# A change to a kernel

A Trainium2 kernel in raw Bass for eight cores. Each change is traced through the code before it is run; then its result is given, and at the end why.

## The inputs

The reference program's inputs, by name, type and shape, before any split over the cores:

~~~text
L0_attn_x: float32 [4, 4096, 1024]
L0_attn_ln1_w: float32 [1024]
L0_attn_ln1_b: float32 [1024]
L0_attn_qkv_w: float32 [3072, 1024]
L0_attn_qkv_b: float32 [3072]
L0_attn_proj_w: float32 [1024, 1024]
L0_attn_proj_b: float32 [1024]
L0_attn_ln2_w: float32 [1024]
L0_attn_ln2_b: float32 [1024]
L0_attn_fc1_w: float32 [4096, 1024]
L0_attn_fc1_b: float32 [4096]
L0_attn_fc2_w: float32 [1024, 4096]
L0_attn_fc2_b: float32 [1024]
L0_ffn_w1: float32 [8, 1024, 512]
L0_ffn_b1: float32 [8, 512]
L0_ffn_w2: float32 [8, 512, 1024]
L0_ffn_b2: float32 [8, 1024]
L0_ffn_centroids: float32 [8, 1024]
L0_ffn_w_route: float32 [8, 1024]
L0_c: float32 [4, 1024]
L0_wmod: float32 [1024, 6144]
~~~

## The kernel

This version passes the check below. Parts that the changes do not touch are left out, as marked.

~~~python
import numpy as np
import ml_dtypes
import concourse.bass as bass
import concourse.mybir as mybir
from concourse.bass_utils import run_bass_kernel_spmd
F32 = mybir.dt.float32
BF16 = mybir.dt.bfloat16
I32 = mybir.dt.int32
U32 = mybir.dt.uint32
AF = mybir.ActivationFunctionType
ALU = mybir.AluOpType
AX = mybir.AxisListType
ts = bass.ts
D = 1024
NT = 16
HEADS = 16
WIN = 384
DFF = 4096
NEXP = 8
DEXP = 512
EPS = 1e-5
QSCALE = 0.125
PARTS = (11, 5)
SLOTS = (29, 17)
NSTEP = NT * 8
def plan():
# ... lines 27 to 31 left out
    for t in range(NT):
        g, r = divmod(t, 4)
        G = g + 1
# ... lines 35 to 95 left out
ON_ACT = ("K", "Q", "V", "Z", "HV")
PLAN = plan()
UNITS = [u for s in range(-1, NSTEP + 1) for u in PLAN[s]]
assert len(set(UNITS)) == len(UNITS)
INDEX = {u: i for i, u in enumerate(UNITS)}
NTH = {}
# ... lines 102 to 124 left out
ROOT = roots()
STEP = {}
# ... lines 127 to 129 left out
def order():
    lead = SLOTS[0] - SLOTS[1]
    out = [(0, s) for s in range(lead)]
    for s in range(SLOTS[1]):
        out += [(1, s), (0, lead + s)]
    return out
def part_of(t):
    return 0 if t < PARTS[0] else 1
def place(t):
    return t + 1 if t < PARTS[0] else t - PARTS[0] + 1
ITEMS = order()
class Chain:
    def __init__(self, e, sem):
        self.e, self.sem, self.n = e, sem, 0
    def sig(self, inst):
        inst.then_inc(self.sem, 1)
        self.n += 1
    def wait(self):
        self.e.wait_ge(self.sem, self.n)
def slots_of(t):
    return [x % 8 for x in range(max(t - 1, 0), t + 2)]
def runs_of(t):
    out = []
    for j, s in enumerate(slots_of(t)):
        if out and s == out[-1][1] + out[-1][2]:
            out[-1][2] += 1
        else:
            out.append([j, s, 1])
    return out
def build_program():
    nc = bass.Bass("TRN2", target_bir_lowering=False, detect_race_conditions=False)
    def din(name, shape, dtype=F32):
        return nc.dram_tensor(name, list(shape), dtype, kind="ExternalInput").ap()
    x_in = din("x_in", [(NT + 1) * 128, D])
# ... lines 164 to 183 left out
    def scr(name, shape, dtype=F32):
        return nc.dram_tensor(name, list(shape), dtype, kind="Internal").ap()
    s_h = scr("s_h", [NT, 128, D])
    s_x1 = scr("s_x1", [NT, 128, D])
# ... lines 188 to 191 left out
    s_w1 = scr("s_w1", [NEXP, 128, 8 * DEXP], BF16)
    s_w2 = scr("s_w2", [NEXP, 128, 4 * D], BF16)
    s_mod = scr("s_mod", [1, 4 * D])
    y_out = [nc.dram_tensor(f"y{q}", [(PARTS[q] + 1) * 128, D], F32, kind="ExternalOutput").ap()
             for q in range(2)]
    sem = nc.alloc_semaphore
    def sems(*names):
        return [sem(n) for n in names]
    base = (nc.sbuf_base + 31) & ~31
    top = {"at": base}
    def put(name, shape, dtype, at=None):
        size = int(np.prod(shape[1:])) * (2 if dtype == BF16 else 4)
        if at is None:
            at = (top["at"] + 31) & ~31
            top["at"] = at + size
        assert at % 32 == 0 and at + size <= nc.sbuf_top, (name, at, size)
        return nc.alloc_sbuf_tensor_at(name, list(shape), dtype, offset=at).ap()
    def room(size):
        at = (top["at"] + 31) & ~31
        top["at"] = at + size
        assert top["at"] <= nc.sbuf_top, top
        return at
    KB = 1024
# ... lines 215 to 231 left out
    bst, mv, rs = ({k: [stat[:, 16 * (2 * j + i) + c0:16 * (2 * j + i) + c1] for i in range(2)]
                    for j, k in enumerate("xhys")} for c0, c1 in ((0, 12), (12, 14), (14, 16)))
# ... lines 234 to 256 left out
    F1 = room(64 * KB)
    ms_at, wk_at, wv_at, wq_at = F1, F1 + 16 * KB, F1 + 32 * KB, F1 + 48 * KB
    G1 = room(40 * KB)
    R2 = room(64 * KB)
# ... lines 261 to 299 left out
    banks = [nc.alloc_psum_tensor(f"bank{i}", [128, 512], F32) for i in range(8)]
    def bf(i):
        return banks[i].ap()
    def bb(i):
        return banks[i].bitcast(BF16).ap()
    def c3(ap, n):
        return ap.rearrange("p (c w) -> p c w", c=n)
    dve_ch, act_ch = sems("dve_ch", "act_ch")
# ... lines 308 to 326 left out
    def wait_unit(e, u):
        e.wait_ge(fevA if u[0] in ON_ACT else fevD, NTH[u])
    def wait_bank(e, i):
        if i >= 2:
            wait_unit(e, UNITS[i - 2])
    def sp_att(e):
        e.dma_start(smalls, smalls_in).then_inc(ldsm, 16)
        e.dma_start(ident_bf, ident_bf_in).then_inc(ld0, 16)
        for t in range(3):
            e.dma_start(xh[t], x_in[ts(t, 128), :]).then_inc(ldx[t], 16)
        e.dma_start(ident32, ident32_in).then_inc(ld0, 16)
        e.dma_start(cent, cent_in).then_inc(ld0, 16)
# ... lines 339 to 349 left out
        def prep(tau):
            if tau < NT:
                e.wait_ge(hrdy, tau + 1)
                e.dma_start(s_h[tau, :, :], xh[tau % 3]).then_inc(sth[tau % 3], 16)
            if tau + 3 <= NT:
                e.wait_ge(nrd, tau + 1)
                e.wait_ge(sth[tau % 3], 16 * (tau // 3 + 1))
                e.dma_start(xh[tau % 3], x_in[ts(tau + 3, 128), :]).then_inc(ldx[tau % 3], 16)
        def h_again(t):
            e.wait_ge(sth[t % 3], 16 * (t // 3 + 1))
            if t >= 2:
                e.wait_ge(stx1[t % 2], 16 * (t // 2))
                e.wait_ge(n2rd, t - 1)
            e.dma_start(hre[t % 2], s_h[t, :, :]).then_inc(ldh[t % 2], 16)
# ... lines 364 to 367 left out
        for t in range(NT + 1):
            if t >= 1:
                wait_unit(e, ("P", t - 1, 1))
                e.dma_start(s_x1[t - 1, :, :], hre[(t - 1) % 2]).then_inc(stx1[(t - 1) % 2], 16)
            if 2 <= t <= 9:
                wait_unit(e, ("M", t - 2, 0))
# ... lines 374 to 390 left out
        def cols(w, width, c0, n):
            return bass.AP(w.tensor, c0, [[width, 128], [128 * width, 8], [1, n]])
# ... lines 393 to 400 left out
        def mod_piece(n):
            if n >= 2:
                e.wait_ge(fmm, INDEX[("M", n - 2, 0)] + 1)
            e.dma_start(mst[n % 2], cols(wmod, 6 * D, 2 * D + n * 512, 512)).then_inc(ldmp[n % 2], 16)
        def fc1_block(b):
            e.dma_start(fc1w[:, b], cols(wfc1T, DFF, b * 512, 512)).then_inc(ldf1s[b], 16)
# ... lines 407 to 438 left out
    def pe_unit(e, u):
        kind, a, b = u
        i = INDEX[u]
        F = 6 + i % 2
# ... lines 443 to 523 left out
    def wait_pT(e, s):
        e.wait_ge(pteD if s % 2 == 0 else pteA, s // 2 + 1)
    def pe_ptrans(e, s):
        t = s // 8
        e.wait_ge(exd, 2 * s + 2)
        if s >= 1:
            wait_pT(e, s - 1)
        for x in range(2):
            for j in range(len(slots_of(t))):
                tr = e.transpose(bb(3)[:, ts(3 * x + j, 128)], Pb[s % 2][:, x, ts(j, 128)], ident_bf)
        tr.then_inc(ptm, 1)
# ... lines 535 to 576 left out
    def dve_unit(e, ch, u):
        kind, a, b = u
        i = INDEX[u]
        F = 6 + i % 2
# ... lines 581 to 609 left out
    def dve_stats(e, ch, k, t, X):
        e.bn_stats(bst[k][t % 2][:, 0:6], X[:, 0:512])
        ch.sig(e.bn_stats(bst[k][t % 2][:, 6:12], X[:, 512:1024]))
    def dve_aggr(e, ch, k, t):
        ch.wait()
        e.bn_aggr(mv[k][t % 2], bst[k][t % 2]).then_inc(rqs, 1)
        e.wait_ge(rqs, ROOT[k, t])
    def dve_shift(e, k, t):
        r = rs[k][t % 2]
        e.wait_ge(rqd, ROOT[k, t])
        return e.scalar_tensor_tensor(r[:, 1:2], mv[k][t % 2][:, 0:1], -1.0, r[:, 0:1],
                                      ALU.mult, ALU.mult)
    def pool_root(e, k, t):
        v = rs[k][t % 2][:, 1:2]
        e.wait_ge(rqs, ROOT[k, t])
        e.tensor_scalar(v, mv[k][t % 2][:, 1:2], EPS, None, ALU.add).then_inc(veps, 1)
        e.wait_ge(veps, STEP[k, t])
        e.tensor_tensor(rs[k][t % 2][:, 0:1], v, halves[:, 0:1], ALU.pow).then_inc(rqd, 1)
    def dve_prep(e, ch, tau, piece):
        X = xh[tau % 3]
# ... lines 630 to 650 left out
    def dve_ln2(e, ch, t, piece):
        if piece == 0:
            e.wait_ge(fevD, NTH[("P", t, 1)])
            dve_stats(e, ch, "y", t, hre[t % 2])
        elif piece == 1:
            if t >= 2:
                e.wait_ge(n2rd, t - 1)
            dve_aggr(e, ch, "y", t)
        else:
            dve_shift(e, "y", t).then_inc(n2st, 1)
    def dve_max(e, s):
        w = 128 * len(slots_of(s // 8))
        for x in range(2):
            i = 2 * s + x
            e.wait_ge(scm, i + 1)
            if i >= 8:
                e.wait_ge(exd, i - 7)
            e.tensor_reduce(nm[:, i % 8:i % 8 + 1], bf(i % 3)[:, 0:w], AX.X, ALU.min
                            ).then_inc(mxs, 1)
    def pT_views(s):
        w = 128 * len(slots_of(s // 8))
        return c3(pT[s % 2], 2)[:, :, 0:w], c3(bb(3)[:, 0:768], 2)[:, :, 0:w]
    def dve_ptcopy(e, s):
        e.wait_ge(ptm, s + 1)
        if s >= 2:
            e.wait_ge(avm, s - 1)
        dst, src = pT_views(s)
        e.tensor_copy(dst, src).then_inc(pteD, 1)
    def dve_norm(e, ch, q):
        t, r = divmod(q, 4)
        e.wait_ge(avm, 2 * q + 2)
        av = bf(4 + q % 2)[:, 0:260].rearrange("p (h w) -> p h w", h=4)
        ch.sig(e.reciprocal(rc.rearrange("p (h w) -> p h w", h=4), av[:, :, 64:65]))
        ch.wait()
        if t >= 2:
            e.wait_ge(fmm, INDEX[("A", t - 2, 0)] + 1)
        rb = bass.AP(rc.tensor, rc.offset, [[rc.ap[0][0], 128], [1, 4], [0, 64]])
        e.tensor_tensor(c3(ao[t % 2][:, ts(r, 256)], 4), av[:, :, 0:64], rb, ALU.mult
                        ).then_inc(nrm, 1)
    def dve_att(e, ch):
# ... lines 691 to 697 left out
        e.wait_ge(crepr, 1)
        cb = bass.AP(c_bf.tensor, c_bf.offset, [[c_bf.ap[0][0], 128], [1, 8], [0, 128]])
        e.tensor_copy(crep, cb).then_inc(crepr, 1)
        e.tensor_scalar(qb8, qkvb[:, 0:8], -QSCALE, None, ALU.mult)
        e.wait_ge(ld0, LD0)
        e.tensor_copy(c3(rt_bf, 8)[:, :, 8:16], c3(wr_st, 8))
        e.tensor_copy(fc2b_bf, fc2b32[32:33, :])
        e.tensor_copy(vb_bf, qkvb[:, 16:24]).then_inc(smr, 1)
# ... lines 706 to 709 left out
        for x in range(2):
            op = e.tensor_scalar(rep_c[:, ts(x, 512)], bf(2 + x), 1.0, None, ALU.add)
        op.then_inc(modr, 1)
        e.wait_ge(modr, 1)
# ... lines 714 to 728 left out
        for s in range(NSTEP):
            t, p = divmod(s, 8)
            if s + 1 < NSTEP:
                dve_max(e, s + 1)
            if s >= 1 and (s - 1) % 2 == 0:
                dve_ptcopy(e, s - 1)
            for u in PLAN[s]:
                if u[0] not in ON_ACT:
                    dve_unit(e, ch, u)
            if p < 6 and t + 8 <= NT:
                dve_prep(e, ch, t + 8, p)
            if t >= 1 and p >= 5:
                dve_ln2(e, ch, t - 1, p - 5)
            if p % 2 == 0 and s >= 2:
                dve_norm(e, ch, s // 2 - 1)
        dve_norm(e, ch, NSTEP // 2 - 1)
    def dve_cent(e, ch):
        e.wait_ge(cenr, 1)
        e.engine_nop().then_inc(rqs, 1)
        e.wait_ge(rqd, ROOT["c", 0])
        ch.sig(e.reciprocal(css[:, 1:2], css[:, 1:2]))
        ch.wait()
        e.tensor_scalar(cnorm_bf, cent, css[:, 1:2], None, ALU.mult).then_inc(cenr, 1)
    def act_unit(e, u):
        kind, a, b = u
        i = INDEX[u]
        F = 6 + i % 2
# ... lines 756 to 761 left out
        elif kind == "V" or kind == "HV":
            t, n = (a, b) if kind == "V" else (NT, a)
            dst = vS[:, t % 8, :].rearrange("p (h w) -> p h w", h=HEADS)[:, 8 * n:8 * n + 8, 0:64]
            op = e.activation(dst, c3(bf(F), 8), AF.Copy)
        else:
            for c in range(2):
# ... lines 768 to 773 left out
    def act_n(e, tau):
        e.wait_ge(nst, tau + 1)
        if 4 <= tau < NT:
            e.wait_ge(fmm, INDEX[("T", tau // 4 - 1, 3)] + 1)
        r = rs["h"][tau % 2]
        e.activation(nn[tau % 4] if tau < NT else nnh, xh[tau % 3], AF.Identity,
                     scale=r[:, 0:1], bias=r[:, 1:2]).then_inc(nrd, 1)
    def act_n2(e, t):
        e.wait_ge(n2st, t + 1)
        if t >= 4:
            e.wait_ge(fmm, INDEX[("Z", t // 4 - 1, 3)] + 1)
        r = rs["y"][t % 2]
        e.activation(n2[t % 4], hre[t % 2], AF.Identity, scale=r[:, 0:1], bias=r[:, 1:2]
                     ).then_inc(n2rd, 1)
    def act_softmax(e, s):
        w = 128 * len(slots_of(s // 8))
        if s >= 2:
            e.wait_ge(ptm, s - 1)
        for x in range(2):
            i = 2 * s + x
            e.wait_ge(mxs, i + 1)
            e.activation(Pb[s % 2][:, x, 0:w], bf(i % 3)[:, 0:w], AF.Exp,
                         bias=nm[:, i % 8:i % 8 + 1], scale=-1.0).then_inc(exd, 1)
    def act_ptcopy(e, s):
        e.wait_ge(ptm, s + 1)
        if s >= 2:
            e.wait_ge(avm, s - 1)
        dst, src = pT_views(s)
        e.activation(dst, src, AF.Copy).then_inc(pteA, 1)
    def act_att(e):
        e.wait_ge(ldsm, 16)
# ... lines 805 to 809 left out
        units = [u for u in PLAN[-1] if u[0] in ON_ACT]
        for n, u in enumerate(units):
            act_unit(e, u)
            if n % 5 == 4 and n // 5 < 4:
                act_n(e, 4 + n // 5)
        act_softmax(e, 0)
        for s in range(NSTEP):
            t, p = divmod(s, 8)
            if s >= 1 and (s - 1) % 2 == 1:
                act_ptcopy(e, s - 1)
            if s + 1 < NSTEP:
                act_softmax(e, s + 1)
            for u in PLAN[s]:
                if u[0] in ON_ACT:
                    act_unit(e, u)
            if p == 6 and t + 8 <= NT:
                act_n(e, t + 8)
            if p == 0 and t >= 2:
                act_n2(e, t - 2)
        act_ptcopy(e, NSTEP - 1)
    gT = put("gT", [128, 32, 512], BF16, G1)
    rep_gb = put("rep_gb", [128, D], F32, G1 + 32 * KB)
    gtmp = put("gtmp", [128, D], F32, G1 + 36 * KB)
    fc2w = put("fc2w", [128, 32, D], BF16, R2)
    xr = put("xr", [128, D], F32, R3)
    rep_g = put("rep_g", [128, D], F32, R3 + 4 * KB)
    rep_sb = put("rep_sb", [128, D], F32, R3 + 8 * KB)
    rep_cb = put("rep_cb", [128, D], F32, R3 + 12 * KB)
    h2bf = [put(f"h2bf{i}", [128, D], BF16, R3 + (16 + 2 * i) * KB) for i in range(2)]
    h2T = put("h2T", [128, D], BF16, R3 + 20 * KB)
    x1r = [put(f"x1r{i}", [128, D], F32, R3 + (22 + 4 * i) * KB) for i in range(2)]
    w1_bf = put("w1_bf", [128, NEXP, 8 * DEXP], BF16, F1)
    w2_bf = put("w2_bf", [128, NEXP, 4 * D], BF16, R2)
    yv = [put(f"yv{i}", [128, D], F32, (G1 + 4 * i * KB) if i < 4 else (R3 + (4 * i - 12) * KB))
          for i in range(6)]
    b2_bf = put("b2_bf", [NEXP, D], BF16, G1 + 16 * KB)
    xT = [put("xT0", [128, D], BF16, R3 + 30 * KB), put("xT1", [128, D], BF16, G1 + 18 * KB)]
    trash = put("trash", [128, D], BF16, G1 + 20 * KB)
    hx = [put(f"hx{i}", [128, D], BF16, G1 + k * KB) for i, k in enumerate((36, 38, 22, 24))]
    gX = [put(f"gX{i}", [128, DEXP], BF16, G1 + (26 + i) * KB) for i in range(2)]
    gXT = [put(f"gXT{i}", [128, DEXP], BF16, G1 + (28 + i) * KB) for i in range(2)]
    big = [put(f"big{q}", [128, SLOTS[q] * 8], F32, at) for q, at in
           enumerate((R3 + 30 * KB, G1 + 30 * KB))]
    lrow = [put(f"lrow{q}", [SLOTS[q], 256], F32, at + KB) for q, at in
            enumerate((R3 + 30 * KB, G1 + 30 * KB))]
    RB = 7
    ldf2s = [sem(f"ldf2_{i}") for i in range(8)]
    ldw1 = [sem(f"ldw1_{i}") for i in range(NEXP)]
    ldw2 = [sem(f"ldw2_{i}") for i in range(NEXP)]
    ldrg, ldrs, ldxr, ldgb, ldb1, ldb2 = sems("ldrg", "ldrs", "ldxr", "ldgb", "ldb1", "ldb2")
    ldx1 = sems("ldx1_0", "ldx1_1")
    f1m, gel, f2m, f2e, gready, s2r, h2r, h2sq, h2tr, h2ev, lgm, lge = sems(
        "f1m", "gel", "f2m", "f2e", "gready", "s2r", "h2r", "h2sq", "h2tr", "h2ev", "lgm", "lge")
    mrd, posm, posr, recr, cntm, tblr, eidr, ltm, lstr, ldl, gbr = sems(
        "mrd", "posm", "posr", "recr", "cntm", "tblr", "eidr", "ltm", "lstr", "ldl", "gbr")
    scs = sems("scs0", "scs1")
    sts2 = sems("sts2_0", "sts2_1")
    sth2 = sems("sth2_0", "sth2_1")
    ldhx = [sem(f"ldhx{i}") for i in range(4)]
    adds = [sem(f"adds{i}") for i in range(6)]
    xtr, xte, selr, e1m, gee, gtr, gte, e2m, yev = sems(
        "xtr", "xte", "selr", "e1m", "gee", "gtr", "gte", "e2m", "yev")
    def sp_mlp(e):
        e.wait_ge(stm, 16 * 8)
        e.wait_ge(stx1[1], 16 * 8)
        e.wait_ge(n2rd, NT)
        e.dma_start(rep_g, bass.AP(s_mod.tensor, 0, [[0, 128], [1, D]])).then_inc(ldrg, 16)
        e.wait_ge(stz, 16 * 4)
        e.dma_start(rep_sb, bass.AP(s_mod.tensor, D, [[0, 128], [1, D]])).then_inc(ldrs, 16)
        e.dma_start(rep_cb, bass.AP(s_mod.tensor, 2 * D, [[0, 128], [1, D]])).then_inc(ldrs, 16)
        e.wait_ge(stx1[0], 16 * 8)
        def store_y(t):
            e.wait_ge(s2r, t + 1)
            e.dma_start(y_out[part_of(t)][ts(place(t), 128), :], x1r[t % 2]).then_inc(sts2[t % 2], 16)
        def store_h2(t):
            e.wait_ge(h2r, t + 1)
            e.dma_start(s_h2[part_of(t)][ts(place(t), 128), :], h2bf[t % 2]).then_inc(sth2[t % 2], 16)
        for t in range(NT):
            g, lt = divmod(t, 4)
            if t == 1:
                e.wait_ge(gready, 1)
            if t >= 2:
                store_y(t - 2)
                e.wait_ge(sts2[t % 2], 16 * (t // 2))
            e.dma_start(x1r[t % 2], s_x1[t, :, :]).then_inc(ldx1[t % 2], 16)
            if t >= 1:
                store_h2(t - 1)
            e.dma_start(xr, x_in[ts(t, 128), :]).then_inc(ldxr, 16)
            if lt == 0:
                e.wait_ge(f1m, 32 * (g + 1))
                if g < 3:
                    e.dma_start(zT.rearrange("p c w -> p (c w)"), s_zT[g + 1]).then_inc(ldz, 16)
                else:
                    e.dma_start(rep_gb, bass.AP(s_mod.tensor, 3 * D, [[0, 128], [1, D]])
                                ).then_inc(ldgb, 16)
        store_y(NT - 2)
        e.wait_ge(ldb1, 32)
        e.wait_ge(f2m, 2 * NT)
        e.dma_start(b2_bf, s_b2).then_inc(ldb2, 16)
        store_y(NT - 1)
        store_h2(NT - 1)
    def pool_scatter(e, t):
        e.wait_ge(recr, t + 1)
        if t == 0:
            e.wait_ge(ldum, 96)
        for c in range(2):
            e.indirect_dma_start(s_list[part_of(t)],
                                 bass.IndirectOffsetOnAxis(idx2[t % 2][:, c:c + 1], 0),
                                 rec[t % 2][:, 2 * c:2 * c + 2], None).then_inc(scs[t % 2], 16)
    def pool_power(e, k, t):
        e.wait_ge(rqs, ROOT[k, t])
        if k == "r":
            e.tensor_tensor(rinv, ssq, halves[:, 0:1], ALU.pow).then_inc(rqd, 1)
        else:
            e.tensor_tensor(e2, e_const, dif, ALU.pow).then_inc(rqd, 1)
    def pool_blocks(e, q):
        last = PARTS[0] if q == 0 else NT
        e.wait_ge(tblr, q + 1)
        e.wait_ge(scs[0], 32 * ((last + 1) // 2))
        e.wait_ge(scs[1], 32 * (last // 2))
        n = SLOTS[q]
        e.indirect_dma_start(lrow[q], None, s_list[q].rearrange("(b w) c -> b (w c)", w=128),
                             bass.IndirectOffsetOnAxis(blk[0:n, :], 0)).then_inc(ldl, 16)
    def pool_mlp(e):
        e.dma_start(s_b2, b2_in).then_inc(ldb1, 16)
        e.wait_ge(avm, NSTEP)
        for b in range(8):
            if b == 6:
                e.wait_ge(fmm, INDEX[("P", 15, 1)] + 1)
            src = bass.AP(wfc2T.tensor, b * 4 * 128 * D, [[D, 128], [128 * D, 4], [1, D]])
            e.dma_start(fc2w[:, 4 * b:4 * b + 4], src).then_inc(ldf2s[b], 16)
        e.dma_start(b1_bf, b1_in).then_inc(ldb1, 16)
        pool_root(e, "y", 15)
        for t in range(NT):
            lt = t % 4
            if lt >= 2:
                pool_scatter(e, t - 2)
            if t == 14:
                pool_rows(e, 0)
                pool_rows(e, 1)
            pool_root(e, "s", t)
            if t < 8:
                src = bass.AP(w1_in.tensor, t * D * DEXP, [[DEXP, 128], [128 * DEXP, 8], [1, DEXP]])
                e.dma_start(s_w1[t].rearrange("p (k n) -> p k n", k=8), src).then_inc(ldf1s[t], 16)
                src = bass.AP(w2_in.tensor, t * D * DEXP, [[D, 128], [128 * D, 4], [1, D]])
                e.dma_start(s_w2[t].rearrange("p (k n) -> p k n", k=4), src).then_inc(ldf2s[t], 16)
            if lt >= 1:
                pool_power(e, "r", t - 1)
                pool_power(e, "g", t - 1)
            if lt == 3 and t < NT - 1:
                pool_scatter(e, t - 1)
                pool_power(e, "r", t)
                pool_power(e, "g", t)
                pool_scatter(e, t)
            if t == 11:
                pool_blocks(e, 0)
    def pe_r(e, t, bank):
        e.wait_ge(h2r, t + 1)
        if t >= 1:
            e.wait_ge(h2ev, t)
        for c in range(8):
            tr = e.transpose(bb(bank)[:, ts(c, 128)], h2bf[t % 2][:, ts(c, 128)], ident_bf)
        tr.then_inc(h2tr, 1)
    def pe_l(e, t):
        e.wait_ge(h2ev, t + 1)
        if t >= 1:
            e.wait_ge(lge, t)
        else:
            wait_unit(e, ("Z", 3, 2))
            wait_unit(e, ("Z", 3, 3))
        for k in range(8):
            mm = e.matmul(bf(RB)[:, 0:16], h2T[:, ts(k, 128)], rt_bf[:, ts(k, 16)],
                          start=(k == 0), stop=(k == 7))
        mm.then_inc(lgm, 1)
    def pe_x(e, t):
        e.wait_ge(mrd, t + 1)
        if t >= 1:
            e.wait_ge(posr, t)
        e.matmul(bf(RB)[:, 16:24], tri, m_bf, start=True, stop=False)
        e.matmul(bf(RB)[:, 16:24], ones_all, macc[part_of(t)], start=False, stop=True
                 ).then_inc(posm, 1)
    def pe_n(e, q):
        e.wait_ge(recr, PARTS[0] if q == 0 else NT)
        e.wait_ge(posr, 12 if q == 0 else NT)
        e.matmul(bf(RB)[:, 24:32], ones_all, macc[q], start=True, stop=True).then_inc(cntm, 1)
    def pe_lists(e, q):
        n = SLOTS[q]
        e.wait_ge(ldl, 16 * (q + 1))
        l3 = lrow[q].rearrange("s (w c) -> s c w", c=2)
        e.transpose(bf(RB)[:, 64:64 + n], l3[:, 0, :], ident32[0:n, 0:n])
        e.transpose(bf(RB)[:, 128:128 + n], l3[:, 1, :], ident32[0:n, 0:n]).then_inc(ltm, 1)
    def pe_mlp(e):
        late = PLAN[NSTEP]
        for g in range(4):
            e.wait_ge(ldz, 16 * (g + 1))
            for m in range(32):
                mu = 32 * g + m
                if g == 0:
# ... lines 1008 to 1010 left out
                    elif m == 4:
                        pe_unit(e, late[1])
                        pe_unit(e, late[2])
                    elif m >= 16 and m < 20:
                        pe_unit(e, late[3 + m - 16])
                else:
                    if m == 2:
                        pe_x(e, 4 * g - 2)
                    elif m == 4:
                        pe_r(e, 4 * g - 1, 3)
                    elif m == 8:
                        pe_l(e, 4 * g - 1)
                    elif m == 16:
                        pe_x(e, 4 * g - 1)
                    elif g == 3 and m == 20:
                        pe_n(e, 0)
                    elif g == 3 and m == 31:
                        pe_lists(e, 0)
                if mu < 3:
# ... lines 1030 to 1036 left out
            for lt in range(4):
                t = 4 * g + lt
                for n in range(2):
                    if t >= 1:
                        e.wait_ge(f2e, 2 * t + n - 1)
                    else:
                        e.wait_ge(nrm, 64)
                    e.matmul(bf(4 + n), ones_all[32:33, :], fc2b_bf[:, ts(n, 512)],
                             start=True, stop=False)
                    for m in range(32):
                        if lt == 0 and n == 0:
                            e.wait_ge(gel, 32 * g + m + 1)
                            if g == 0:
                                e.wait_ge(ldf2s[m // 4], 16)
                        mm = e.matmul(bf(4 + n), gT[:, m, ts(lt, 128)], fc2w[:, m, ts(n, 512)],
                                      start=False, stop=(m == 31))
                    mm.then_inc(f2m, 1)
                    if n == 0:
                        if lt >= 2:
                            pe_x(e, t - 2)
                        if lt >= 1:
                            pe_r(e, t - 1, 3)
                        if t == NT - 1:
                            pe_rows(e, 0)
                    elif lt >= 1:
                        pe_l(e, t - 1)
    def act_sq(e, t):
        e.wait_ge(h2r, t + 1)
        for n in range(2):
            i = 2 * t + n
            if i >= 1:
                e.wait_ge(h2sq, i)
            e.activation(bf(6) if t < NT - 1 else trash[:, ts(n, 512)], h2bf[t % 2][:, ts(n, 512)],
                         AF.Square, accum_out=r2_all[:, i:i + 1]).then_inc(h2sq, 1)
    def act_mlp(e):
        late = PLAN[NSTEP]
        act_n2(e, 14)
        for g in range(4):
            for m in range(32):
                mu = 32 * g + m
                if g == 0:
                    if m == 10:
                        act_n2(e, 15)
                    elif m >= 16 and m < 20:
                        act_unit(e, late[3 + m - 16])
                e.wait_ge(f1m, mu + 1)
                e.activation(gT[:, m, :], bf(mu % 3), AF.Gelu, bias=fc1b[:, m:m + 1]).then_inc(gel, 1)
                if g >= 1 and m == 6:
                    act_sq(e, 4 * g - 1)
            if g == 3:
                for x in range(NEXP):
                    e.wait_ge(ldf1s[x], 32)
                    e.dma_start(w1_bf[:, x, :], s_w1[x]).then_inc(ldw1[x], 16)
            for t in range(4 * g, 4 * g + 3):
                act_sq(e, t)
        act_rows(e, 0)
        e.wait_ge(f2m, 2 * NT)
        for x in range(NEXP):
            e.wait_ge(ldf2s[x], 32)
            e.dma_start(w2_bf[:, x, :], s_w2[x]).then_inc(ldw2[x], 16)
    def dve_mlp(e, ch):
        late = PLAN[NSTEP]
        for u in late[0:3]:
            dve_unit(e, ch, u)
        dve_ln2(e, ch, 15, 0)
        dve_ln2(e, ch, 15, 1)
        dve_ln2(e, ch, 15, 2)
        e.wait_ge(ldrs, 32)
        e.tensor_scalar(rep_cb, rep_cb, 1.0, None, ALU.add)
        e.wait_ge(fmm, INDEX[("P", 15, 1)] + 1)
        dve_gate_row(e, ch, rep_g, x1r[1], ldrg).then_inc(gready, 1)
        for t in range(NT):
            lt = t % 4
            if t == NT - 1:
                for i in range(4):
                    dve_sel(e, i)
            for n in range(2):
                e.wait_ge(f2m, 2 * t + n + 1)
                if n == 0:
                    e.wait_ge(ldx1[t % 2], 16 * (t // 2 + 1))
                y = x1r[t % 2][:, ts(n, 512)]
                e.tensor_add(y, bf(4 + n), y).then_inc(f2e, 1)
                if n == 0:
                    if lt >= 2:
                        dve_route2(e, ch, t - 2)
                    if lt >= 1:
                        dve_h2T(e, t - 1, 3)
            s2 = x1r[t % 2]
            e.wait_ge(f2e, 2 * t + 2)
            ch.sig(e.tensor_mul(s2, s2, rep_g))
            e.wait_ge(ldxr, 16 * (t + 1))
            ch.wait()
            e.tensor_add(s2, s2, xr).then_inc(s2r, 1)
            e.wait_ge(s2r, t + 1)
            dve_stats(e, ch, "s", t, s2)
            dve_aggr(e, ch, "s", t)
            ch.sig(e.scalar_tensor_tensor(xr, s2, mv["s"][t % 2][:, 0:1], rep_cb,
                                          ALU.subtract, ALU.mult))
            ch.wait()
            e.wait_ge(rqd, ROOT["s", t])
            if t >= 2:
                e.wait_ge(h2tr, t - 1)
                e.wait_ge(h2sq, 2 * t - 2)
                e.wait_ge(sth2[t % 2], 16 * (t // 2))
            e.scalar_tensor_tensor(h2bf[t % 2], xr, rs["s"][t % 2][:, 0:1], rep_sb,
                                   ALU.mult, ALU.add).then_inc(h2r, 1)
            if lt >= 1:
                dve_route1(e, ch, t - 1)
            if lt == 3 and t < NT - 1:
                dve_route2(e, ch, t - 1)
                dve_h2T(e, t, 3)
                dve_route1(e, ch, t)
                dve_route2(e, ch, t)
            if t == 11:
                dve_table(e, ch, 0)
                dve_lists(e, 0)
            if t == 13:
                dve_gate_row(e, ch, rep_gb, gtmp, ldgb).then_inc(gbr, 1)
    def dve_h2T(e, t, bank):
        e.wait_ge(h2tr, t + 1)
        if t >= 1:
            e.wait_ge(lgm, t)
        e.tensor_copy(h2T, bb(bank)).then_inc(h2ev, 1)
    def dve_route1(e, ch, t):
        e.wait_ge(h2sq, 2 * t + 2)
        e.tensor_scalar(ssq, r2_all[:, 2 * t:2 * t + 1], r2_all[:, 2 * t + 1:2 * t + 2], 1e-24,
                        ALU.add, ALU.max).then_inc(rqs, 1)
        e.wait_ge(lgm, t + 1)
        e.wait_ge(rqd, ROOT["r", t])
        e.tensor_scalar(lg, bf(RB)[:, 0:8], rinv, None, ALU.mult).then_inc(dve_ch, 1)
        ch.n += 1
        ch.wait()
        e.tensor_add(lg, lg, bf(RB)[:, 8:16]).then_inc(lge, 1)
        e.wait_ge(lge, t + 1)
        for c in range(2):
            top, places = (mx, ix8) if c == 0 else (mx2, ix82)
            chosen = m12[:, 8 * c:8 * c + 8]
            ch.sig(e.max(top, lg))
            ch.wait()
            ch.sig(e.max_index(places, top, lg))
            if c == 1:
                if t >= 1:
                    e.wait_ge(rqd, ROOT["g", t - 1])
                e.tensor_tensor(dif, mx2[:, 0:1], mx[:, 0:1], ALU.subtract).then_inc(rqs, 1)
            ch.wait()
            ch.sig(e.tensor_copy(ixf[:, c:c + 1], places[:, 0:1]))
            ch.wait()
            ch.sig(e.tensor_scalar(chosen, iota8, ixf[:, c:c + 1], None, ALU.is_equal))
            ch.wait()
            if c == 0:
                ch.sig(e.scalar_tensor_tensor(lg, chosen, -1e30, lg, ALU.mult, ALU.add))
                ch.wait()
        e.tensor_add(m_bf, m12[:, 0:8], m12[:, 8:16]).then_inc(mrd, 1)
    def rep(a, dims):
        return bass.AP(a.tensor, a.offset, [[a.ap[0][0], a.ap[0][1]]] + dims)
    def dve_route2(e, ch, t):
        q = part_of(t)
        r = rec[t % 2]
        e.wait_ge(posm, t + 1)
        e.tensor_add(posb, bf(RB)[:, 16:24], ebase[q]).then_inc(posr, 1)
        e.wait_ge(posr, t + 1)
        ch.sig(e.tensor_tensor(c3(prod, 2), c3(m12, 2), rep(posb, [[0, 2], [1, 8]]), ALU.mult))
        ch.wait()
        ch.sig(e.reduce_sum(rep(ixf, [[1, 2], [1, 1]]), c3(prod, 2), axis=AX.X))
        ch.wait()
        if t >= 2:
            e.wait_ge(scs[t % 2], 32 * (t // 2))
        e.tensor_copy(idx2[t % 2], ixf)
        e.wait_ge(rqd, ROOT["g", t])
        ch.sig(e.tensor_scalar(gsum, e2, 1.0, None, ALU.add))
        ch.wait()
        ch.sig(e.reciprocal(r[:, 1:2], gsum))
        ch.wait()
        e.tensor_tensor(r[:, 3:4], r[:, 1:2], e2, ALU.mult)
        e.tensor_scalar(rep(r, [[2, 2]]), rep(pidx, [[0, 2]]), 128.0 * place(t), None, ALU.add)
        e.tensor_add(macc[q], macc[q], m_bf).then_inc(recr, 1)
    def dve_table(e, ch, q):
        P, S = PARTS[q], SLOTS[q]
        def step(op):
            ch.sig(op)
            ch.wait()
        e.wait_ge(cntm, q + 1)
        step(e.tensor_copy(cnt, bf(RB)[:, 24:32]))
        step(e.tensor_tensor(c3(big[q][:, 0:8 * P], 8), rep(cnt, [[1, 8], [0, P]]),
                             rep(thr, [[0, 8], [1, P]]), ALU.is_gt))
        step(e.reduce_sum(rep(tls, [[1, 8], [1, 1]]), c3(big[q][:, 0:8 * P], 8), axis=AX.X))
        step(e.tensor_scalar(tls, tls, 1.0, None, ALU.max))
        step(e.tensor_tensor(c3(big[q][:, 0:64], 8), c3(cmask, 8), rep(tls, [[0, 8], [1, 8]]), ALU.mult))
        step(e.reduce_sum(rep(cum, [[1, 8], [1, 1]]), c3(big[q][:, 0:64], 8), axis=AX.X))
        e.tensor_scalar(wgt, tls, -1.0, float(P), ALU.mult, ALU.add)
        step(e.tensor_scalar(gep, cum, pidx, None, ALU.is_le))
        step(e.tensor_mul(gep, gep, wgt))
        step(e.reduce_sum(blkf, gep, axis=AX.X))
        step(e.tensor_add(blkf, blkf, pidx))
        e.tensor_copy(blk, blkf).then_inc(tblr, 1)
        step(e.tensor_tensor(big[q][:, 0:8 * S].rearrange("p (s x) -> p s x", x=8),
                             rep(siota, [[1, S], [0, 8]]), rep(cum, [[0, S], [1, 8]]), ALU.is_ge))
        step(e.reduce_sum(rep(eid_row, [[1, S], [1, 1]]),
                          big[q][:, 0:8 * S].rearrange("p (s x) -> p s x", x=8), axis=AX.X))
        step(e.tensor_scalar(eid_row, eid_row, 7.0, None, ALU.min))
        e.tensor_copy(eid[q], eid_row[:, 0:S])
        e.tensor_scalar(selc[q], eid_row[:, 0:S], pidx, None, ALU.is_equal).then_inc(eidr, 1)
    def dve_lists(e, q):
        S = SLOTS[q]
        e.wait_ge(ltm, q + 1)
        e.tensor_copy(tok[q], bf(RB)[:, 64:64 + S])
        e.tensor_copy(gat[q], bf(RB)[:, 128:128 + S]).then_inc(lstr, 1)
    def dve_gate_row(e, ch, g, tmp, ld):
        e.wait_ge(ld, 16)
        ch.sig(e.scalar_tensor_tensor(tmp, g, -1.0, g, ALU.mult, ALU.max))
        ch.wait()
        ch.sig(e.tensor_scalar(tmp, tmp, 0.25, None, ALU.max))
        ch.wait()
        ch.sig(e.tensor_scalar(g, g, 0.0, 2.0, ALU.is_ge, ALU.mult))
        ch.wait()
        return e.scalar_tensor_tensor(g, g, -1.0, tmp, ALU.add, ALU.mult)
    NI = len(ITEMS)
    ON_ACT_X = 12
    def pool_rows(e, i):
        q, s = ITEMS[i]
        e.wait_ge(lstr, q + 1)
        if i == 0:
            e.wait_ge(gbr, 1)
        if s == 0:
            last = PARTS[0] if q == 0 else NT
            e.wait_ge(sth2[0], 16 * ((last + 1) // 2))
            e.wait_ge(sth2[1], 16 * (last // 2))
        if i >= 4:
            e.wait_ge(xtr, i - 3)
        elif i >= 2:
            e.wait_ge(f2m, 2 * NT)
        e.indirect_dma_start(hx[i % 4], None, s_h2[q], bass.IndirectOffsetOnAxis(tok[q][:, s:s + 1], 0)
                             ).then_inc(ldhx[i % 4], 16)
    def pool_add(e, i):
        q, s = ITEMS[i]
        before = [j for j in range(i) if ITEMS[j][0] == q]
# ... lines 1273 to 1276 left out
        else:
            last = PARTS[0] if q == 0 else NT
            e.wait_ge(sts2[0], 16 * ((last + 1) // 2))
            e.wait_ge(sts2[1], 16 * (last // 2))
        e.indirect_dma_start(y_out[q], bass.IndirectOffsetOnAxis(tok[q][:, s:s + 1], 0), yv[i % 6],
                             None, compute_op=ALU.add).then_inc(adds[i % 6], 16)
    def pool_exp(e):
        for i in range(2, 4):
            pool_rows(e, i)
        for i in range(NI):
            if i == 2:
                pool_scatter(e, NT - 2)
                pool_power(e, "r", NT - 1)
                pool_power(e, "g", NT - 1)
            if i == 3:
                pool_scatter(e, NT - 1)
            if i == 5:
                pool_blocks(e, 1)
            if i + 4 < NI:
                pool_rows(e, i + 4)
            pool_add(e, i)
    def pe_rows(e, i):
        e.wait_ge(ldhx[i % 4], 16 * (i // 4 + 1))
        if i >= 1:
            e.wait_ge(xte, i)
        for c in range(8):
            tr = e.transpose(bb(0)[:, ts(c, 128)], hx[i % 4][:, ts(c, 128)], ident_bf)
        tr.then_inc(xtr, 1)
    def pe_weights(e, w, v, c):
        return w[:, bass.ds(v, 1), c:c + 512].rearrange("p x n -> p (x n)")
    def pe_forget(e, v):
        for c in range(0, 4096, 512):
            o = pe_weights(e, w1_bf, v, c).offset
            e.free_register(e.lower_val(o * 2))
            e.free_register(e.lower_val(o))
        e.free_register(v.val)
    def pe_expert(e, q, s):
        r = e.alloc_register(f"expert{q}_{s}")
        e.reg_load(r, eid[q][0:1, s:s + 1])
        return e.snap(r, donate=True, min_val=0, max_val=NEXP - 1)
    def pe_first(e, i, v):
        if i < NEXP:
            e.wait_ge(ldw1[i], 16)
        if i >= 1:
            e.wait_ge(gee, i)
        if i == 0:
            e.wait_ge(ldb1, 32)
        e.wait_ge(selr, i + 1)
        e.wait_ge(xte, i + 1)
        e.matmul(bf(1), sel[i % 4], b1_bf, start=True, stop=False)
        for k in range(8):
            w = pe_weights(e, w1_bf, v, 512 * k)
            mm = e.matmul(bf(1), xT[i % 2][:, ts(k, 128)], w, start=False, stop=(k == 7))
            e.free_register(e.lower_val(w.offset * 2 + F1))
        mm.then_inc(e1m, 1)
    def pe_turn(e, i):
        e.wait_ge(gee, i + 1)
        if i >= 1:
            e.wait_ge(gte, i)
        for c in range(4):
            tr = e.transpose(bb(2)[:, ts(c, 128)], gX[i % 2][:, ts(c, 128)], ident_bf)
        tr.then_inc(gtr, 1)
    def y_banks(i):
        return (4, 5) if i % 2 == 0 else (3, 6)
    def pe_second(e, i, v):
        if i < NEXP:
            e.wait_ge(ldw2[i], 16)
        e.wait_ge(gte, i + 1)
        if i == 0:
            e.wait_ge(ldb2, 16)
            e.wait_ge(f2e, 2 * NT)
        elif i == 1:
            e.wait_ge(h2ev, NT - 1)
            e.wait_ge(h2sq, 2 * NT - 2)
        else:
            e.wait_ge(yev, i - 1)
        for n, b in enumerate(y_banks(i)):
            e.matmul(bf(b), sel[i % 4], b2_bf[:, ts(n, 512)], start=True, stop=False)
            for k in range(4):
                w = pe_weights(e, w2_bf, v, 1024 * k + 512 * n)
                mm = e.matmul(bf(b), gXT[i % 2][:, ts(k, 128)], w, start=False, stop=(k == 3))
                e.free_register(e.lower_val(w.offset * 2 + R2))
        mm.then_inc(e2m, 1)
        pe_forget(e, v)
    def pe_late(e, i):
        if i == 2:
            pe_x(e, NT - 2)
            e.wait_ge(xte, i + 1)
            pe_r(e, NT - 1, 0)
        elif i == 3:
            pe_l(e, NT - 1)
        elif i == 4:
            pe_x(e, NT - 1)
        elif i == 5:
            pe_n(e, 1)
        elif i == 8:
            pe_lists(e, 1)
    def pe_exp(e):
        was = None
        for i in range(NI):
            q, s = ITEMS[i]
            pe_late(e, i)
# ... lines 1379 to 1384 left out
            if i == 2:
                e.wait_ge(h2ev, NT)
            if i + 1 < NI:
                pe_rows(e, i + 1)
            if i >= 1:
                pe_second(e, i - 1, was)
            was = v
        pe_turn(e, NI - 1)
        pe_second(e, NI - 1, was)
    def act_rows(e, i):
        e.wait_ge(xtr, i + 1)
        if i >= 2:
            e.wait_ge(e1m, i - 1)
        e.activation(xT[i % 2], bb(0), AF.Copy).then_inc(xte, 1)
    def act_gelu(e, i):
        e.wait_ge(e1m, i + 1)
        if i >= 2:
            e.wait_ge(gtr, i - 1)
        e.activation(gX[i % 2], bf(1), AF.Gelu).then_inc(gee, 1)
    def act_turn(e, i):
        e.wait_ge(gtr, i + 1)
        if i >= 2:
            e.wait_ge(e2m, i - 1)
        e.activation(gXT[i % 2], bb(2)[:, 0:512], AF.Copy).then_inc(gte, 1)
    def act_exp(e):
        for i in range(NI):
            if i >= 1:
                act_turn(e, i - 1)
            act_gelu(e, i)
            if i == 1:
                act_sq(e, NT - 1)
            if i + 1 < ON_ACT_X:
                act_rows(e, i + 1)
        act_turn(e, NI - 1)
    def dve_sel(e, i):
        q, s = ITEMS[i]
        if s == 0 and q == 1:
            e.wait_ge(eidr, 2)
        if i >= 4:
            e.wait_ge(e2m, i - 3)
        e.tensor_scalar(sel[i % 4], ones_all[0:8, :], selc[q][0:8, s:s + 1], None, ALU.mult
                        ).then_inc(selr, 1)
    def dve_rows(e, i):
        e.wait_ge(xtr, i + 1)
        e.wait_ge(e1m, i - 1)
        e.tensor_copy(xT[i % 2], bb(0)).then_inc(xte, 1)
    def dve_y(e, i):
        q, s = ITEMS[i]
        e.wait_ge(e2m, i + 1)
        if i >= 6:
            e.wait_ge(adds[i % 6], 16 * (i // 6))
        for n, b in enumerate(y_banks(i)):
            op = e.scalar_tensor_tensor(yv[i % 6][:, ts(n, 512)], bf(b), gat[q][:, s:s + 1],
                                        rep_gb[:, ts(n, 512)], ALU.mult, ALU.mult)
        op.then_inc(yev, 1)
    def dve_exp(e, ch):
        for i in range(NI):
            if i == 2:
                dve_route2(e, ch, NT - 2)
                dve_h2T(e, NT - 1, 0)
            elif i == 3:
                dve_route1(e, ch, NT - 1)
            elif i == 4:
                dve_route2(e, ch, NT - 1)
            elif i == 5:
                dve_table(e, ch, 1)
            elif i == 8:
                dve_lists(e, 1)
            if i >= 4:
                dve_sel(e, i)
            if i + 1 >= ON_ACT_X and i + 1 < NI:
                dve_rows(e, i + 1)
            if i >= 1:
                dve_y(e, i - 1)
        dve_y(e, NI - 1)
    with nc.Block() as block:
        @block.sync
        def _(e):
            sp_att(e)
            sp_mlp(e)
        @block.tensor
        def _(e):
            pe_att(e)
            pe_mlp(e)
            pe_exp(e)
        @block.vector
        def _(e):
            ch = Chain(e, dve_ch)
            dve_att(e, ch)
            dve_mlp(e, ch)
            dve_exp(e, ch)
        @block.scalar
        def _(e):
            act_att(e)
            act_mlp(e)
            act_exp(e)
        @block.gpsimd
        def _(e):
            pool_att(e)
            pool_mlp(e)
            pool_exp(e)
            for b in range(6):
                e.wait_ge(adds[b], 16 * len(range(b, NI, 6)))
    return nc
def _stage_inputs(inputs):
    f32 = np.float32
    def arr(name):
        return np.asarray(inputs["L0_" + name], f32)
    def fm(v):
        return v.reshape(-1, 128).T
    x = arr("attn_x")
    c = arr("c")
# ... lines 1497 to 1526 left out
    for core in range(8):
# ... lines 1528 to 1530 left out
        m = dict(shared)
        m["x_in"] = np.ascontiguousarray(tiles[order].reshape(17 * 128, D))
        m["smalls_in"] = np.ascontiguousarray(np.concatenate([fm(c[b])] + smalls + [const], axis=1))
        in_maps.append(m)
    return in_maps
_prog_cache = {}
def _get_program():
    key = "program"
    if key not in _prog_cache:
        _prog_cache[key] = build_program()
    return _prog_cache[key]
def kernel(**inputs):
    in_maps = _stage_inputs(inputs)
# ... lines 1544 to 1546 left out
    for core in range(8):
# ... lines 1548 to 1552 left out
        else:
            out[b, 16:32] = y[::-1]
    return out.reshape(4, 4096, D)
~~~

## The check

Each version is built for the chip and then run in the instruction-level simulator with its race detector on. The run must end, and the outputs must be finite and agree with the reference within bounds. A version can fail by a data race, a semaphore race, a deadlock, NaN or inf, wrong values, a read of memory that it has not written, or a refusal by the build. The simulator fills memory that was never written with NaN and refuses most reads of bytes that still belong to an earlier tile. The race detector takes semaphore waits and drains, with what follows from them, as order. Queue order serves between TensorE's matmuls and transposes, except in the row-tile case below; on another engine it does not order a compute instruction's write after an earlier compute instruction's read, whatever the distance. It also counts as data races, when nothing orders them, two engines on one PSUM bank and 32-partition quadrant, reads included; two matmuls from different row tiles of one tiling mode into one bank and quadrant; and two Pool instructions in which different Q7 cores both read or both write the same 16 partitions, the cores being counted from each operand's start partition. A wait on an engine's compute instruction covers its earlier compute instructions. Most reads of SBUF or PSUM bytes last written under another tensor's name are refused, padding included.

## Change 1, to the kernel above

~~~diff
--- before.py
+++ after.py
@@ -838,8 +838,8 @@
     h2bf = [put(f"h2bf{i}", [128, D], BF16, R3 + (16 + 2 * i) * KB) for i in range(2)]
     h2T = put("h2T", [128, D], BF16, R3 + 20 * KB)
     x1r = [put(f"x1r{i}", [128, D], F32, R3 + (22 + 4 * i) * KB) for i in range(2)]
-    w1_bf = put("w1_bf", [128, NEXP, 8 * DEXP], BF16, F1)
-    w2_bf = put("w2_bf", [128, NEXP, 4 * D], BF16, R2)
+    w1_parts = [put(f"w1_part{k}", [128, NEXP, 512], BF16, F1 + 8 * KB * k) for k in range(8)]
+    w2_parts = [put(f"w2_part{k}", [128, NEXP, 512], BF16, R2 + 8 * KB * k) for k in range(8)]
     yv = [put(f"yv{i}", [128, D], F32, (G1 + 4 * i * KB) if i < 4 else (R3 + (4 * i - 12) * KB))
           for i in range(6)]
     b2_bf = put("b2_bf", [NEXP, D], BF16, G1 + 16 * KB)
@@ -854,8 +854,8 @@
             enumerate((R3 + 30 * KB, G1 + 30 * KB))]
     RB = 7
     ldf2s = [sem(f"ldf2_{i}") for i in range(8)]
-    ldw1 = [sem(f"ldw1_{i}") for i in range(NEXP)]
-    ldw2 = [sem(f"ldw2_{i}") for i in range(NEXP)]
+    ldw1 = sem("ldw1")
+    ldw2 = [sem(f"ldw2_{i}") for i in range(NEXP // 2)]
     ldrg, ldrs, ldxr, ldgb, ldb1, ldb2 = sems("ldrg", "ldrs", "ldxr", "ldgb", "ldb1", "ldb2")
     ldx1 = sems("ldx1_0", "ldx1_1")
     f1m, gel, f2m, f2e, gready, s2r, h2r, h2sq, h2tr, h2ev, lgm, lge = sems(
@@ -884,17 +884,24 @@
         def store_h2(t):
             e.wait_ge(h2r, t + 1)
             e.dma_start(s_h2[part_of(t)][ts(place(t), 128), :], h2bf[t % 2]).then_inc(sth2[t % 2], 16)
+        def load_x1(t):
+            e.dma_start(x1r[t % 2], s_x1[t, :, :]).then_inc(ldx1[t % 2], 16)
+        def load_x(t):
+            e.dma_start(xr, x_in[ts(t, 128), :]).then_inc(ldxr, 16)
+        load_x1(0)
+        load_x(0)
+        e.wait_ge(gready, 1)
+        load_x1(1)
         for t in range(NT):
             g, lt = divmod(t, 4)
-            if t == 1:
-                e.wait_ge(gready, 1)
-            if t >= 2:
-                store_y(t - 2)
-                e.wait_ge(sts2[t % 2], 16 * (t // 2))
-            e.dma_start(x1r[t % 2], s_x1[t, :, :]).then_inc(ldx1[t % 2], 16)
             if t >= 1:
+                e.wait_ge(s2r, t)
+                load_x(t)
+                store_y(t - 1)
                 store_h2(t - 1)
-            e.dma_start(xr, x_in[ts(t, 128), :]).then_inc(ldxr, 16)
+                if t + 1 < NT:
+                    e.wait_ge(sts2[(t - 1) % 2], 16 * ((t - 1) // 2 + 1))
+                    load_x1(t + 1)
             if lt == 0:
                 e.wait_ge(f1m, 32 * (g + 1))
                 if g < 3:
@@ -902,7 +909,6 @@
                 else:
                     e.dma_start(rep_gb, bass.AP(s_mod.tensor, 3 * D, [[0, 128], [1, D]])
                                 ).then_inc(ldgb, 16)
-        store_y(NT - 2)
         e.wait_ge(ldb1, 32)
         e.wait_ge(f2m, 2 * NT)
         e.dma_start(b2_bf, s_b2).then_inc(ldb2, 16)
@@ -942,8 +948,6 @@
         pool_root(e, "y", 15)
         for t in range(NT):
             lt = t % 4
-            if lt >= 2:
-                pool_scatter(e, t - 2)
             if t == 14:
                 pool_rows(e, 0)
                 pool_rows(e, 1)
@@ -953,6 +957,8 @@
                 e.dma_start(s_w1[t].rearrange("p (k n) -> p k n", k=8), src).then_inc(ldf1s[t], 16)
                 src = bass.AP(w2_in.tensor, t * D * DEXP, [[D, 128], [128 * D, 4], [1, D]])
                 e.dma_start(s_w2[t].rearrange("p (k n) -> p k n", k=4), src).then_inc(ldf2s[t], 16)
+            if lt >= 2:
+                pool_scatter(e, t - 2)
             if lt >= 1:
                 pool_power(e, "r", t - 1)
                 pool_power(e, "g", t - 1)
@@ -1052,14 +1058,14 @@
                                       start=False, stop=(m == 31))
                     mm.then_inc(f2m, 1)
                     if n == 0:
-                        if lt >= 2:
-                            pe_x(e, t - 2)
                         if lt >= 1:
                             pe_r(e, t - 1, 3)
                         if t == NT - 1:
                             pe_rows(e, 0)
                     elif lt >= 1:
                         pe_l(e, t - 1)
+                        if lt >= 2:
+                            pe_x(e, t - 2)
     def act_sq(e, t):
         e.wait_ge(h2r, t + 1)
         for n in range(2):
@@ -1086,14 +1092,19 @@
             if g == 3:
                 for x in range(NEXP):
                     e.wait_ge(ldf1s[x], 32)
-                    e.dma_start(w1_bf[:, x, :], s_w1[x]).then_inc(ldw1[x], 16)
+                for k in range(8):
+                    src = s_w1[:, :, ts(k, 512)].rearrange("x p n -> p x n")
+                    e.dma_start(w1_parts[k], src).then_inc(ldw1, 16)
             for t in range(4 * g, 4 * g + 3):
                 act_sq(e, t)
         act_rows(e, 0)
         e.wait_ge(f2m, 2 * NT)
-        for x in range(NEXP):
+        for x in range(0, NEXP, 2):
             e.wait_ge(ldf2s[x], 32)
-            e.dma_start(w2_bf[:, x, :], s_w2[x]).then_inc(ldw2[x], 16)
+            e.wait_ge(ldf2s[x + 1], 32)
+            for k in range(8):
+                src = s_w2[x:x + 2, :, ts(k, 512)].rearrange("x p n -> p x n")
+                e.dma_start(w2_parts[k][:, x:x + 2, :], src).then_inc(ldw2[x // 2], 16)
     def dve_mlp(e, ch):
         late = PLAN[NSTEP]
         for u in late[0:3]:
@@ -1116,11 +1127,8 @@
                     e.wait_ge(ldx1[t % 2], 16 * (t // 2 + 1))
                 y = x1r[t % 2][:, ts(n, 512)]
                 e.tensor_add(y, bf(4 + n), y).then_inc(f2e, 1)
-                if n == 0:
-                    if lt >= 2:
-                        dve_route2(e, ch, t - 2)
-                    if lt >= 1:
-                        dve_h2T(e, t - 1, 3)
+                if n == 0 and lt >= 1:
+                    dve_h2T(e, t - 1, 3)
             s2 = x1r[t % 2]
             e.wait_ge(f2e, 2 * t + 2)
             ch.sig(e.tensor_mul(s2, s2, rep_g))
@@ -1130,16 +1138,24 @@
             e.wait_ge(s2r, t + 1)
             dve_stats(e, ch, "s", t, s2)
             dve_aggr(e, ch, "s", t)
-            ch.sig(e.scalar_tensor_tensor(xr, s2, mv["s"][t % 2][:, 0:1], rep_cb,
-                                          ALU.subtract, ALU.mult))
+            if t >= 1:
+                e.wait_ge(h2sq, 2 * t)
+            for n, b in enumerate((3, 6)):
+                op = e.scalar_tensor_tensor(bf(b), s2[:, ts(n, 512)], mv["s"][t % 2][:, 0:1],
+                                            rep_cb[:, ts(n, 512)], ALU.subtract, ALU.mult)
+            ch.sig(op)
             ch.wait()
             e.wait_ge(rqd, ROOT["s", t])
             if t >= 2:
                 e.wait_ge(h2tr, t - 1)
                 e.wait_ge(h2sq, 2 * t - 2)
                 e.wait_ge(sth2[t % 2], 16 * (t // 2))
-            e.scalar_tensor_tensor(h2bf[t % 2], xr, rs["s"][t % 2][:, 0:1], rep_sb,
-                                   ALU.mult, ALU.add).then_inc(h2r, 1)
+            for n, b in enumerate((3, 6)):
+                op = e.scalar_tensor_tensor(h2bf[t % 2][:, ts(n, 512)], bf(b), rs["s"][t % 2][:, 0:1],
+                                            rep_sb[:, ts(n, 512)], ALU.mult, ALU.add)
+            op.then_inc(h2r, 1)
+            if lt >= 2:
+                dve_route2(e, ch, t - 2)
             if lt >= 1:
                 dve_route1(e, ch, t - 1)
             if lt == 3 and t < NT - 1:
@@ -1302,21 +1318,20 @@
         for c in range(8):
             tr = e.transpose(bb(0)[:, ts(c, 128)], hx[i % 4][:, ts(c, 128)], ident_bf)
         tr.then_inc(xtr, 1)
-    def pe_weights(e, w, v, c):
-        return w[:, bass.ds(v, 1), c:c + 512].rearrange("p x n -> p (x n)")
+    def pe_weights(e, part, v):
+        return part[:, bass.ds(v, 1), :].rearrange("p x n -> p (x n)")
     def pe_forget(e, v):
-        for c in range(0, 4096, 512):
-            o = pe_weights(e, w1_bf, v, c).offset
-            e.free_register(e.lower_val(o * 2))
-            e.free_register(e.lower_val(o))
+        o = pe_weights(e, w1_parts[0], v).offset
+        e.free_register(e.lower_val(o * 2))
+        e.free_register(e.lower_val(o))
         e.free_register(v.val)
     def pe_expert(e, q, s):
         r = e.alloc_register(f"expert{q}_{s}")
         e.reg_load(r, eid[q][0:1, s:s + 1])
         return e.snap(r, donate=True, min_val=0, max_val=NEXP - 1)
     def pe_first(e, i, v):
-        if i < NEXP:
-            e.wait_ge(ldw1[i], 16)
+        if i == 0:
+            e.wait_ge(ldw1, 16 * 8)
         if i >= 1:
             e.wait_ge(gee, i)
         if i == 0:
@@ -1325,9 +1340,9 @@
         e.wait_ge(xte, i + 1)
         e.matmul(bf(1), sel[i % 4], b1_bf, start=True, stop=False)
         for k in range(8):
-            w = pe_weights(e, w1_bf, v, 512 * k)
+            w = pe_weights(e, w1_parts[k], v)
             mm = e.matmul(bf(1), xT[i % 2][:, ts(k, 128)], w, start=False, stop=(k == 7))
-            e.free_register(e.lower_val(w.offset * 2 + F1))
+            e.free_register(e.lower_val(w.offset * 2 + F1 + 8 * KB * k))
         mm.then_inc(e1m, 1)
     def pe_turn(e, i):
         e.wait_ge(gee, i + 1)
@@ -1339,8 +1354,8 @@
     def y_banks(i):
         return (4, 5) if i % 2 == 0 else (3, 6)
     def pe_second(e, i, v):
-        if i < NEXP:
-            e.wait_ge(ldw2[i], 16)
+        if i < NEXP and i % 2 == 0:
+            e.wait_ge(ldw2[i // 2], 16 * 8)
         e.wait_ge(gte, i + 1)
         if i == 0:
             e.wait_ge(ldb2, 16)
@@ -1353,9 +1368,9 @@
         for n, b in enumerate(y_banks(i)):
             e.matmul(bf(b), sel[i % 4], b2_bf[:, ts(n, 512)], start=True, stop=False)
             for k in range(4):
-                w = pe_weights(e, w2_bf, v, 1024 * k + 512 * n)
+                w = pe_weights(e, w2_parts[2 * k + n], v)
                 mm = e.matmul(bf(b), gXT[i % 2][:, ts(k, 128)], w, start=False, stop=(k == 3))
-                e.free_register(e.lower_val(w.offset * 2 + R2))
+                e.free_register(e.lower_val(w.offset * 2 + R2 + 8 * KB * (2 * k + n)))
         mm.then_inc(e2m, 1)
         pe_forget(e, v)
     def pe_late(e, i):
@@ -1450,8 +1465,8 @@
                 dve_table(e, ch, 1)
             elif i == 8:
                 dve_lists(e, 1)
-            if i >= 4:
-                dve_sel(e, i)
+            if i >= 3 and i + 1 < NI:
+                dve_sel(e, i + 1)
             if i + 1 >= ON_ACT_X and i + 1 < NI:
                 dve_rows(e, i + 1)
             if i >= 1:
~~~

### Trace

1. Hunks in order.
- `w1_bf`/`w2_bf` become eight tiles each, `[128, 8, 512]` BF16 (8 KB), at F1+8KB·k and R2+8KB·k.
- `ldw1` becomes one semaphore; `ldw2` becomes four.
- `sp_mlp`: `x1r` is loaded one tile ahead; `xr` is loaded after `s2r`; stores move to t-1.
- `pool_mlp`: `pool_scatter(t-2)` moves below `pool_root` and the staging.
- `pe_mlp`: `pe_x(t-2)` moves from n==0 to after `pe_l(t-1)`.
- `act_mlp`: weight DMAs go per part.
- `dve_mlp`: `dve_route2(t-2)` moves after the `h2bf` write; the scratch in `xr` moves to banks 3 and 6.
- `pe_weights`, `pe_forget`, `pe_first`, `pe_second` use the parts; `dve_sel` runs one item earlier.

2. Weight tiles. 8·512·2 = 8192 bytes, and eight of them give 64 KB, the old size of F1 and R2. Old column 512·k of `w1_bf` is part k. Old column 1024·k+512·n of `w2_bf` is part 2k+n, which `pe_second` names. The loads take `ts(k, 512)` of `s_w1` and `s_w2`, so the contents agree. Source and target are both p, x, n with 1 KB runs, 128 partitions outermost: a legal HWDGE copy.

3. Is F1 free at the load? ACT issues it after the g==3 gelus, the last of which waited `f1m` 128. R2 is loaded after `f2m` 32, the last read of `fc2w`. All of `ldf1s[x]` reach 32 first; Pool stages these at t<8, long before g==3, and nothing there depends on ACT's later work.

4. Does `pe_first` read unloaded bytes? At i==0 it waits `ldw1` 128, which is the whole total of eight DMAs, so partial counts cannot satisfy it. For w2, items 0 to 11 are q=0 blocks. `tls` is at least 1 per expert, so block i has expert at most i. i=0 waits `ldw2[0]` 128 (experts 0, 1); i=1 needs no more; i=2 waits `ldw2[1]` (2, 3); i=6 waits `ldw2[3]`. Loaded in time.

5. Registers. All parts share offset v·512, freed once in `pe_forget`; in `pe_first` each address register is freed with `w.offset * 2 + F1 + 8 * KB * k`. Whether the builder folds the two constants into the expression it cached is unseen. No verdict rests on this.

6. SP, first trips. `load_x1(0)` and `load_x(0)` follow the same waits as before. `load_x1(1)` waits `gready`, incremented by the last instruction that reads `tmp` = `x1r[1]`. `gready` needs `ldrg`/`ldrs`, issued earlier, and PE's late units at m==4, so SP does not block itself.
At t=1: `s2r` 1, `load_x(1)`; `xr` was last read by the add that gave `s2r` 1, and DVE no longer writes it. Then `store_y(0)`, `store_h2(0)` (waits `h2r` 1), `sts2[0]` 16, `load_x1(2)` into `x1r[0]`.

7. DVE still reads `s2` after `s2r`, in `dve_stats` and the subtract. Can `load_x1(t+1)` overwrite it? `store_h2(t-1)` stands before it and waits `h2r` t, which follows those reads. Ordered.

8. SP, middle and last. At t=4 it waits `f1m` 64; x and x1 of tile 4 are already requested, and zT for g=1 was loaded at t=0, so PE reaches 64. At t=15 `store_y(14)` goes out and there is no further `load_x1`; after the loop come `store_y(15)` and `store_h2(15)`. Each parity of `sts2` has eight stores. Store 10 is waited at t=11 before store 12 is issued, so Pool's wait for 96 has one meaning.

9. Banks 3 and 6 at t=0. The late Z units read banks 6 and 7 on ACT at m 16 to 19, and the last `act_ptcopy` read bank 3. The gelu with `gel` 32 follows both on ACT; PE waits it, then `f2m` 1 reaches DVE. Free.

10. Bank 3 at t≥1. `pe_r(t-1, 3)` writes it; `dve_h2T(t-1, 3)` waits `h2tr` t and reads it, at n==0 or at the end of the preceding lt==3 trip. DVE then waits `f2e` 2t+2, from a later DVE add, so its own read is covered before the new write. `pe_r(t)` waits `h2r` t+1, after the last read of the bank.

11. Bank 6. `act_sq(t-1)` writes it and ends at `h2sq` 2t, exactly the added `e.wait_ge(h2sq, 2 * t)`. `act_sq(t)` waits `h2r` t+1. At t=4g the needed `act_sq(4g-1)` is at m==6, and the preceding DVE trip already waited it through `dve_route1`. No cycle.

12. `pe_second(1)` writes banks 3 and 6 but waits `h2ev` 15 and `h2sq` 30, both met before DVE's t=15 writes. A race? It is called at PE i=2, after `pe_late(2)`, whose `pe_r(NT-1, 0)` waits `h2r` 16; `h2ev` 16 follows too. That closes it.

13. Legality. Each half is 512 fp32, one bank. The first instruction writes fp32 to PSUM from SBUF inputs; the second has one PSUM input, and the Trainium skill allows VectorE one tensor input from PSUM. `ch.sig(op)` on the second half covers the first.

14. Bank 7 after the reorder. At t=6, PE issues `pe_l(5)`, then `pe_x(4)`. `lgm` 6 could let DVE read columns 0:16 while `pe_x(4)` writes: a collision? DVE runs `dve_route2(4)` first, waiting `posm` 5, so `pe_x(4)` has ended before `dve_route1(5)` reads. The next `pe_l(6)` waits `h2ev` 7, after both. `pe_x(4)` itself waits `mrd` 5, after `dve_route1(4)`'s reads. At lt==1 there is no `pe_x`. At lt==3 the tail keeps its order, with `pe_x(4g+2)` at m==2.

15. Shared small tiles. `dve_route2(t-2)` still precedes `dve_route1(t-1)`, so `m_bf`, `m12` and `macc` keep their sequence. Pool rewrites `e2` only after `rqs` for g(t-1), raised after `dve_route2(t-2)`. The order of `rqs` increments is unchanged (s(t), r(t-1), g(t-1)), so the unseen `ROOT` table is not disturbed.

16. Pool. DVE's `recr` t-1 now needs `rqd` of s(t); the scatter stands after `pool_root(e, "s", t)`, so no cycle. `dve_route2(4)` needs g(4), done on Pool at t=5. At t=14 the rows wait `gbr` (DVE t=13); then root and scatter(12). At t=15 scatter(13) meets `recr` 14.

17. `dve_sel`. At i=3, `dve_sel(4)` waits `e2m` 1 before overwriting `sel[0]`; the last is item 45 at i=44. Item 12 at i=11 waits `eidr` 2, given at i==5. Items 4 to 45 are each made once. `dve_y(i-2)` already waited for a larger `e2m`, so it adds no stall.

18. Left out: `pool_add`, `pe_exp` and `roots` in part. Weighing: no fault found. The riskiest new access is `pe_second(1)` on banks 3 and 6 against DVE's scratch at t=15; `pe_r(NT-1, 0)`'s `e.wait_ge(h2r, t + 1)` orders it. Remaining doubt lies in register freeing. The forecast is a pass.

Verdict before the run: it passes the check (chance of passing: 84 in 100).

### Result

The version passed the check. It also gave the right result on a Trainium2 chip.

## Why change 1 passed

A near version read memory that it had not written, or went out of bounds:

~~~text
RuntimeError: Attempt to read data for sbuf tensor w1_part0_163 (id: 126) accessed memory that's potentially conflicting with
  - w1_bf_139 (line 208, 
~~~

From that version to this one (the hunks that bear on the fault; 3 others are left out):

~~~diff
--- before.py
+++ after.py
@@ -839,6 +839,6 @@
     h2T = put("h2T", [128, D], BF16, R3 + 20 * KB)
     x1r = [put(f"x1r{i}", [128, D], F32, R3 + (22 + 4 * i) * KB) for i in range(2)]
-    w1_bf = put("w1_bf", [128, 8, NEXP * DEXP], BF16, F1)
-    w2_bf = put("w2_bf", [128, 8, NEXP * 512], BF16, R2)
+    w1_parts = [put(f"w1_part{k}", [128, NEXP, 512], BF16, F1 + 8 * KB * k) for k in range(8)]
+    w2_parts = [put(f"w2_part{k}", [128, NEXP, 512], BF16, R2 + 8 * KB * k) for k in range(8)]
     yv = [put(f"yv{i}", [128, D], F32, (G1 + 4 * i * KB) if i < 4 else (R3 + (4 * i - 12) * KB))
           for i in range(6)]
@@ -1093,12 +1093,17 @@
                 for x in range(NEXP):
                     e.wait_ge(ldf1s[x], 32)
-                    e.dma_start(w1_bf[:, :, ts(x, 512)], c3(s_w1[x], 8)).then_inc(ldw1[x], 16)
+                for k in range(8):
+                    src = s_w1[:, :, ts(k, 512)].rearrange("x p n -> p x n")
+                    e.dma_start(w1_parts[k], src).then_inc(ldw1, 16)
             for t in range(4 * g, 4 * g + 3):
                 act_sq(e, t)
         act_rows(e, 0)
         e.wait_ge(f2m, 2 * NT)
-        for x in range(NEXP):
+        for x in range(0, NEXP, 2):
             e.wait_ge(ldf2s[x], 32)
-            e.dma_start(w2_bf[:, :, ts(x, 512)], c3(s_w2[x], 8)).then_inc(ldw2[x], 16)
+            e.wait_ge(ldf2s[x + 1], 32)
+            for k in range(8):
+                src = s_w2[x:x + 2, :, ts(k, 512)].rearrange("x p n -> p x n")
+                e.dma_start(w2_parts[k][:, x:x + 2, :], src).then_inc(ldw2[x // 2], 16)
     def dve_mlp(e, ch):
         late = PLAN[NSTEP]
@@ -1314,6 +1319,4 @@
             tr = e.transpose(bb(0)[:, ts(c, 128)], hx[i % 4][:, ts(c, 128)], ident_bf)
         tr.then_inc(xtr, 1)
-    w1_parts = [put(f"w1_part{k}", [128, NEXP, 512], BF16, F1 + 8 * KB * k) for k in range(8)]
-    w2_parts = [put(f"w2_part{k}", [128, NEXP, 512], BF16, R2 + 8 * KB * k) for k in range(8)]
     def pe_weights(e, part, v):
         return part[:, bass.ds(v, 1), :].rearrange("p x n -> p (x n)")
~~~

The easiest place to break was the expert weights' name. In the near version `e.dma_start(w1_bf[:, :, ts(x, 512)], c3(s_w1[x], 8))` wrote F1 as `w1_bf`, while `pe_weights` read the aliases `w1_parts`, declared just above it. The bytes coincide: part k starts at 8 KB·k and expert x at column 512·x in both layouts. The message names `w1_part0` as the tensor read and `w1_bf` as the conflicting owner; the reader is likely the expert matmul in `pe_first`. The deciding rule comes from the check and this message: most reads of SBUF or PSUM bytes last written under another tensor's name are refused.

Here `w1_bf` is gone from F1. `w1_parts` is declared with the other tiles, and `e.dma_start(w1_parts[k], src).then_inc(ldw1, 16)` writes every part under the name that is read. R2 has the same form with `w2_parts`; the near version's reads through `w2_parts` of bytes loaded as `w2_bf` would likely have been refused too (not run). Since addresses and contents agree, the near version would likely have computed correctly on a chip (not run).

PSUM scratch holds as well: `e.wait_ge(h2sq, 2 * t)` follows `act_sq(t-1)`, and `pe_r(NT-1, 0)` waits `h2r` 16 before `pe_second(1)`.

The trace in hindsight. The forecast was right. Steps 2 to 4 close the weight path by address, content and count (eight DMAs, `ldw1` 128); no step tests that writer and reader share a tensor name, which is what the near version broke. Steps 10 to 12 close the real PSUM risk: `act_sq(t-1)` ends at `h2sq` 2t, and `h2r` 16 precedes `pe_second(1)`. Step 14 orders bank 7. Step 5 left address folding open; the pass settles that the build has registers enough. Steps 5, 9 and 15 lean on unseen builder code, `plan` and `roots`; step 18 says so of other parts.

To carry over. When one weight tile is split into several at the same addresses, check that the DMA writes through the same tensor names that the matmuls read; equal bytes and a complete wait do not satisfy this checker.
